# A change to a kernel

A Trainium2 kernel in raw Bass. Each change is traced through the code before it is run; then its result is given, and at the end why.

## The inputs

The reference program's inputs, by name, type and shape:

~~~text
x: float32 [8, 256, 512]
cond_2048: float32 [8, 512]
L0_cond_Wq: float32 [256, 256]
L0_cond_Wk: float32 [256, 256]
L0_cond_Wv: float32 [256, 256]
L0_cond_b: float32 [1]
L0_ffn_gate_W_packed: int32 [4096, 256]
L0_ffn_gate_scales: float32 [4096, 16]
L0_ffn_up_W_packed: int32 [4096, 256]
L0_ffn_up_scales: float32 [4096, 16]
L0_ffn_down_W_packed: int32 [512, 2048]
L0_ffn_down_scales: float32 [512, 128]
~~~

## The kernel

This version passes the check below. Parts that the changes do not touch are left out, as marked.

~~~python
from contextlib import ExitStack
import concourse.bass as bass
import numpy as np
from concourse import mybir
P = 128
B, C, T = 8, 256, 512
F = 4096
NHEAD, DH = 16, 16
CK = C // P
TT = T // P
BLOCK = 32
QUADS = NHEAD // 4
UNIT_HEADS = P // DH
HALF = 64
SLOTS = NHEAD // 2
SEED_ROW = 48
MAX_ROW = 51
STACK_ROWS = 53
SEED_Q = 1024.0
MASK_K = 32768.0
MAX_K = 16.0
SCORE_SCALE = DH ** -0.5
Y_SCALE = 64.0
W_SCALE = 64.0
I_SCALE = 64.0
CODE_SCALE = 2.0 ** 6
UNITS = F // P
GROUP = 4
CHUNKS = B * C // 512
PAIRS = UNITS // 2
FAST_PAIRS = (CHUNKS - 1) * PAIRS
GU_RING = 3
D_RING = 2 * GROUP
IN_RING = GROUP + 1
AHEAD_UNITS = 3
IN_A = (6, 3, 4)
IN_B = (5, 0, 1, 2)
BLOCKS = 7
A11, A12, A22, S3, S4, S1, S2 = range(BLOCKS)
B11, B21, B22, T1, T2, T3, T4 = range(BLOCKS)
PRODUCTS = ((A11, B11), (S2, T2), (A12, B21), (S1, T1), (S3, T3), (S4, B22), (A22, T4))
C12, C22, C11, C21 = range(4)
SOLO = 2
HALVED = 4
WORDS = 2 * P + 2 * P + 256
DQ_STEPS = 3
W_HALVES = 2
STACK_DMAS = 10
MAX_DMAS = 2
def build(nc, x, mask, bias, wq, wk, wv, packed, scales, out):
    f32, f16, f8, u32 = mybir.dt.float32, mybir.dt.float16, mybir.dt.float8e4, mybir.dt.uint32
    ALU, ACT, AX = mybir.AluOpType, mybir.ActivationFunctionType, mybir.AxisListType
    ctx = ExitStack()
    with ctx:
        def sb(name, shape, dt):
            return ctx.enter_context(nc.sbuf_tensor(name, shape, dt))
        def ps(name, shape, dt):
            return ctx.enter_context(nc.psum_tensor(name, shape, dt))
        def sem(name):
            return ctx.enter_context(nc.semaphore(name))
        ffn_y = sb("ffn_y", [P, 2, 2, BLOCKS, 2, C], f16)
        first_y = ffn_y[:, 1].rearrange("p a n k t -> p (a n k t)")
        y_hi, y_lo = (first_y[:, i * TT * 512:(i + 1) * TT * 512].rearrange("p (k t) -> p k t", k=TT) for i in range(2))
        spare = first_y[:, 2 * TT * 512:].bitcast(f32)
        s_sums = spare[:, 0:1024].rearrange("p (n w) -> p n w", n=2)
        dq_size = spare[:, 1024:1408].bitcast(u32).rearrange("p (a w) -> p a w", a=2)
        ffn_w = sb("ffn_w", [P, 2 * BLOCKS * 1024 + D_RING * 1024 + 2048], f16)
        slot = BLOCKS * 1024
        fast_w = ffn_w[:, 0:2 * slot].rearrange("p (s n a w) -> p s n a w", s=2, n=BLOCKS, a=2)
        d_ring = ffn_w[:, 2 * slot:2 * slot + D_RING * 1024].rearrange("p (s a w) -> p s a w", s=D_RING, a=2)
        last_w = ffn_w[:, 2 * slot + D_RING * 1024:]
        u2 = last_w[:, 0:1024].bitcast(f32).rearrange("p (m t) -> p m t", m=2)
        s_half = last_w.rearrange("p (n a w) -> p n a w", n=2, a=2)
        dq_w = ffn_w[:, 0:6144].bitcast(f32).rearrange("p (u h w) -> p u h w", u=2, h=3)
        dq_nibbles = [ffn_w[:, i * slot + 6144:i * slot + 6912].bitcast(u32).rearrange("p (a w) -> p a w", a=2)
                      for i in range(2)]
        gu_ring = ffn_w[:, slot:slot + 6144].rearrange("p (s h a w) -> p s h a w", s=GU_RING, h=2, a=2)
        fast_dram = nc.dram_tensor("fast_parts", [PAIRS, P, BLOCKS, 2, 512], f16, kind="Internal").ap()
        d_dram = nc.dram_tensor("down_parts", [PAIRS, P, 2, 2, 512], f16, kind="Internal").ap()
        big = sb("big", [P, 8192], f32)
        dq_scales = big[:, 0:2 * WORDS].rearrange("p (n w) -> p n w", n=2)
        dq_code = big[:, 2 * WORDS:2 * WORDS + WORDS // 2].bitcast(u32).rearrange("p (a w) -> p a w", a=2)
        p_exp = big[:, 2048:8192].rearrange("p (s e i q) -> p s e i q", s=3, e=2, i=2)
        p_new = big[:, 0:2048].rearrange("p (n e q) -> p n e q", n=2, e=2)
        p_half = big[:, 2048:8192].bitcast(f16).rearrange("p (s c e i q) -> p s c e i q", s=3, c=2, e=2, i=2)
        acc = sb("acc", [P, 4, T], f32)
        stack = NHEAD * T
        wide = sb("wide", [P, 3 * stack], f16)
        q_stack = wide[:, 0:stack].rearrange("p (b s q) -> p b s q", b=2, q=T)
        k_stack = wide[:, stack:2 * stack].rearrange("p (b s q) -> p b s q", b=2, q=T)
        v_words = TT * NHEAD * 32
        v_rows = wide[:, 2 * stack:2 * stack + 2 * v_words].bitcast(f32).rearrange(
            "p (u n d) -> p u n d", u=2, n=TT * UNIT_HEADS)
        v_half = wide[:, 2 * stack:2 * stack + 2 * v_words].rearrange(
            "p (u n c d) -> p u n c d", u=2, n=TT * UNIT_HEADS, c=2)
        parts = wide[:, 2 * stack + 2 * v_words:].rearrange("p (u n q) -> p u n q", u=2, q=T)
        qk = [[[parts[:, u, 2 * s + i, :] for i in range(2)] for u in range(2)] for s in range(2)]
        small = sb("small", [P, 2560], f32)
        x_in = small[:, 0:1024].rearrange("p (k t) -> p k t", k=CK)
        w_parts = [[small[:, 1024 + i * 512:1024 + (i + 1) * 512].bitcast(f16).rearrange(
            "p (e k o) -> p e k o", e=2, k=CK)[:, e] for e in range(2)] for i in range(3)]
        pair_c = sb("pair_c", [P, 2, 4, C], f32)
        gate_c, up_c = pair_c[:, 0], pair_c[:, 1]
        gelu = gate_c.rearrange("p (u n) t -> p u (n t)", u=2)
        inter = up_c[:, 0:2].rearrange("p n t -> p (n t)")
        av_sb = sb("av_sb", [P, T], f32)
        t_f = sb("t_f", [P, 4, 2, 64], f32)
        y_f = sb("y_f", [P, TT, 64], f32)
        y_rec = sb("y_rec", [P, TT, 4], f32)
        maxima = sb("maxima", [P, 2, 16], f32)
        max_rows = [sb("max_hi", [16, P], f16), sb("max_lo", [16, P], f16)]
        ident = sb("ident", [P, P], f32)
        any_key = sb("any_key", [P, B], f32)
        act_warm = sb("act_warm", [1, 1], f32)
        any_now = sb("any_now", [P, 1], f32)
# ... lines 116 to 128 left out
        any_dram = nc.dram_tensor("any_keys", [B, 1], f32, kind="Internal").ap()
        seed_dram = nc.dram_tensor("seed_rows", [B, 3, T], f16, kind="Internal").ap()
        qk_dram = nc.dram_tensor("qk_parts", [2, 4, DH, UNIT_HEADS, T], f16, kind="Internal").ap()
        psum = ps("psum", [P, 8, 512], f32)
        p_av, p_misc = psum[:, 6, :], psum[:, 7, :]
        def part_bank(n):
            return psum[:, 2 + n % 2, :]
        def score_bank(b, i):
            return 2 * i if b < SOLO else 0
        def out_bank(r):
            return psum[:, 2 + r % 2, :]
# ... lines 140 to 186 left out
        w_f_s = sem("w_f_s")
        w_hi_s = sem("w_hi_s")
        w_lo_s = sem("w_lo_s")
        s_f_s = sem("s_f_s")
# ... lines 191 to 197 left out
        fast_in = [sem("fast_in0"), sem("fast_in1")]
# ... lines 199 to 219 left out
        pool_spare = nc.gpsimd.alloc_register("pool_spare")
        block = ctx.enter_context(nc.Block())
        AHEAD = 10
        PLAN = (
# ... lines 224 to 232 left out
        SHARED_PLAN = (
# ... lines 234 to 242 left out
        WORK = ("Q0", "K0", "Q1", "K1", "V0", "V1")
# ... lines 244 to 263 left out
        def of_batch(b, g):
            return (b, g) if g < 4 else (b + 1, g - 4)
        def of_side(side, g):
            return side if g < 4 else 1 - side
        def head_of(g, e, i):
            return 8 * (g // 2) + 4 * e + 2 * (g % 2) + i
        def v_at(g, e, i, k):
            h = head_of(g, e, i)
            return h // UNIT_HEADS, UNIT_HEADS * k + h % UNIT_HEADS
        def attention():
            for b in range(B):
                yield b, 0, "any", None
                for g in range(QUADS):
                    for step, arg in plan(g, b == 0, b == B - 1, b >= SOLO):
                        yield b, g, step, arg
            for step in "| A2 | A3 | AO | | Y | YN | |".split():
                yield B, 0, step, None
        def pieces_after(r):
            if r < 2:
                return [(0, 0), (0, 1)] if r == 0 else []
            return [(r // 2, r % 2)] + ([(FAST_PAIRS // 2, 0), (FAST_PAIRS // 2, 1)] if r == FAST_PAIRS - 1 else [])
        def first_chunk():
            for u in range(UNITS):
                for step in ("G0", "G1", "G2", "G3", "U0", "U1", "U2", "U3"):
                    yield [("ffn", u, None, step, None)]
                if u >= GROUP and u % GROUP == 0:
                    for r in range(4):
                        for i in range(GROUP):
                            yield [("ffn", u, None, "D", (u // GROUP - 1, r, i))]
        def fast_chunk(c):
            for r in range(PAIRS * (c - 1), PAIRS * c):
                late = [("fast", r - 1, None, name, None) for name in ("gelu", "inter", "halves")] if r == 2 else []
                for n in range(len(PRODUCTS)):
                    for m in range(2):
                        yield late + [("fast", r, None, "product", (n, m))]
                        late = []
                steps = [(g, half, n, i) for g, half in pieces_after(r) for n in range(2) for i in range(GROUP)]
                for at, (g, half, n, i) in enumerate(steps):
                    late = [("fast", r, None, {2: "gelu", 4: "inter", 6: "halves"}[at], None)] if at in (2, 4, 6) else []
                    yield [("fast", r, None, "down", (g, half, n, i, at // GROUP))] + late
# ... lines 304 to 326 left out
        def wait_from(eng, sem, value):
            if not isinstance(value, int) or value > 0:
                eng.wait_ge(sem, value)
        def wait_apart(eng, spare, sem, value):
            eng.wait_ge(sem, value)
            eng.reg_mov(spare, 0)
        def half_slot(b, g, k):
            return (4 * (4 * b + g) + k) % 3
        def v_slice(u):
            return v_half[:, u]
        def group_free(eng, n):
            wait_from(eng, sum_mm, 4 * (n // GROUP - 1))
        def pair(value):
            return float(np.array([value, value], np.float16).view(np.float32)[0])
        def load_x(sp, b):
            sp.dma_start(x_in, x[b].rearrange("(k p) t -> p k t", p=P)).then_inc(x_loaded, 16)
        def load_unit(sp, n):
            wait_from(sp, w_f_s, n - 1)
            sp.dma_start(dq_nibbles[n % 2][:, 1], packed[n]).then_inc(dq_in[n % 2], 16)
            sp.dma_start(dq_scales[:, n % 2],
                         scales[n].unsqueeze(1).broadcast_to([8, 16, WORDS])).then_inc(dq_in[n % 2], 16)
        def spill_unit(sp, n):
            sp.wait_ge(w_lo_s, W_HALVES * n + W_HALVES)
            if n % 2 == 0:
                sp.dma_start(fast_dram[n // 2, :, A11:A12 + 1], gu_ring[:, n % GU_RING]).then_inc(gu_out[n % GU_RING], 16)
            else:
                sp.dma_start(fast_dram[n // 2, :, A22], gu_ring[:, n % GU_RING, 1]).then_inc(gu_out[n % GU_RING], 16)
            sp.dma_start(d_dram[n // 2, :, n % 2], d_ring[:, n % D_RING]).then_inc(d_out[n % D_RING], 16)
        def spill_sums(sp, p, i):
            sp.wait_ge(s_lo_s, 2 * p + i + 1)
            n = (S3, S1)[i]
            sp.dma_start(fast_dram[p, :, n:n + 2], s_half).then_inc(s_out, 16)
        def load_fast(sp, r):
            if r == 0:
                sp.wait_ge(w_lo_s, W_HALVES * UNITS)
                sp.wait_ge(s_lo_s, 2 * PAIRS - 1)
            elif r == 1:
                sp.wait_ge(up_mm, UNITS)
                for i in range(GU_RING):
                    sp.wait_ge(gu_out[i], 16 * len(range(i, UNITS, GU_RING)))
            else:
                sp.wait_ge(part_mm, len(PRODUCTS) * (r - 1))
            if r < PAIRS:
                sp.wait_ge(s_out, 32 * r + 32)
                for n in (2 * r, 2 * r + 1):
                    sp.wait_ge(gu_out[n % GU_RING], 16 * (n // GU_RING + 1))
            sp.dma_start(fast_w[:, r % 2], fast_dram[r % PAIRS]).then_inc(fast_in[r % 2], 16)
        def load_down(sp, r):
            if r < 2:
                sp.wait_ge(sum_mm, 4 * (UNITS // GROUP - 1))
            else:
                sp.wait_ge(piece_mm, 4 * (r // 2))
            if r < PAIRS:
                for n in (2 * r, 2 * r + 1):
                    sp.wait_ge(d_out[n % D_RING], 16 * (n // D_RING + 1))
            n = 2 * r % D_RING
            sp.dma_start(d_ring[:, n:n + 2], d_dram[r % PAIRS]).then_inc(d_in[r % 4], 16)
        def store_rows(sp, c, half):
            for i in range(2):
                r = 2 * half + i
                sp.wait_ge(piece_add, 32 * c + 2 * half + i + 1)
                sp.dma_start(out[(4 * c + r) * P:(4 * c + r + 1) * P, :], acc[:, r, :]).then_inc(stored[half], 16)
        def load_rows(sp, c, half):
            wait_from(sp, stored[half], 32 * c)
            n = 4 * c + 2 * half
            sp.dma_start(acc[:, 2 * half:2 * half + 2, :],
                         x.rearrange("b (k p) t -> p (b k) t", p=P)[:, n:n + 2, :]).then_inc(acc_in[half], 16)
        def store_qk(sp, b, u, side):
            sp.wait_ge(qk_lo, 4 * b + 2 * u + side + 1)
            for n in (2 * side, 2 * side + 1):
                sp.dma_start(qk_dram[u, n].rearrange("r h q -> h r q"), parts[:, u, n]).then_inc(qk_out[u], 16)
        def fill_half(eng, b, side, u, e):
            slots = slice(4 * u, 4 * u + 4)
            r, heads = HALF * e, slice(4 * e, 4 * e + 4)
            eng.dma_start(q_stack[r:r + 32, side, slots, :],
                          qk_dram[u, 0, :, heads].unsqueeze(1).broadcast_to([DH, 2, 4, T])).then_inc(stack_in[u], 16)
            eng.dma_start(q_stack[r + 32:r + 48, side, slots, :], qk_dram[u, 1, :, heads]).then_inc(stack_in[u], 16)
            eng.dma_start(k_stack[r:r + 32, side, slots, :],
                          qk_dram[u, 2:4, :, heads].rearrange("n d s q -> d n s q")).then_inc(stack_in[u], 16)
            eng.dma_start(k_stack[r + 32:r + 48, side, slots, :], qk_dram[u, 2, :, heads]).then_inc(stack_in[u], 16)
            eng.dma_start(k_stack[r + SEED_ROW:r + SEED_ROW + 3, side, slots, :],
                          seed_dram[b].unsqueeze(1).broadcast_to([3, 4, T])).then_inc(stack_in[u], 16)
        def fill_stack(sp, b, side, u, again):
            sp.wait_ge(qk_out[u], 64 * b + 64)
            if again:
                sp.wait_ge(score_mm, 32 * (b - 2) + 16 * u + 16)
            for e in range(2):
                fill_half(sp, b, side, u, e)
        def move_max(sp, b, side, g):
            sp.wait_ge(max_lo_s, 4 * b + g + 1)
            for i in range(2):
                sp.dma_start(q_stack[MAX_ROW + i::HALF, side, 2 * g:2 * g + 2, :].rearrange(
                    "e h (t q) -> e (h t) q", q=P), max_rows[i][:, :]).then_inc(max_in, 16)
        def weight_f(pool, n):
            pool.wait_ge(dq_step, DQ_STEPS * n + DQ_STEPS)
            wait_from(pool, w_lo_s, W_HALVES * (n - 1))
            wait_from(pool, s_lo_s, n - 1)
            wait_from(pool, s_f_s, 4 * ((n - 1) // 2))
            nc.gpsimd.tensor_tensor(dq_w[:, n % 2].rearrange("p h (e w) -> p e h w", e=2),
                                    dq_code.bitcast(f8).rearrange("p e (h w) -> p e h w", h=3),
                                    dq_scales[:, n % 2].rearrange("p (h w) -> p h w", h=3).unsqueeze(1).broadcast_to(
                                        [P, 2, 3, WORDS // 3]), ALU.mult).then_inc(w_f_s, 1)
        def weight_sums(pool, p):
            even, odd = dq_w[:, 0], dq_w[:, 1]
            pool.wait_ge(w_f_s, 2 * p + 2)
            wait_from(pool, s_lo_s, 2 * p)
            nc.gpsimd.tensor_tensor(s_sums[:, 0], odd[:, 0], odd[:, 1], ALU.add).then_inc(s_f_s, 1)
            wait_apart(pool, pool_spare, s_f_s, 4 * p + 1)
            nc.gpsimd.tensor_tensor(s_sums[:, 1], s_sums[:, 0], even[:, 0], ALU.subtract).then_inc(s_f_s, 1)
            pool.wait_ge(w_lo_s, W_HALVES * (2 * p + 1))
            wait_apart(pool, pool_spare, s_f_s, 4 * p + 2)
            nc.gpsimd.tensor_tensor(even[:, 0], even[:, 0], odd[:, 0], ALU.subtract).then_inc(s_f_s, 1)
            nc.gpsimd.tensor_tensor(even[:, 1], even[:, 1], s_sums[:, 1], ALU.subtract).then_inc(s_f_s, 1)
        def sums_of(i):
            return s_sums if i else dq_w[:, 0, 0:2]
        def sums_hi(act, p, i):
            act.wait_ge(s_f_s, 4 * p + 4)
            wait_from(act, s_out, 16 * (2 * p + i))
            nc.scalar.activation(s_half[:, :, 0], sums_of(i), ACT.Copy, scale=CODE_SCALE * W_SCALE).then_inc(s_hi_s, 1)
        def sums_lo(dve, p, i):
            dve.wait_ge(s_hi_s, 2 * p + i + 1)
            nc.vector.scalar_tensor_tensor(out=s_half[:, :, 1], in0=sums_of(i), scalar=CODE_SCALE * W_SCALE,
                                           in1=s_half[:, :, 0], op0=ALU.mult, op1=ALU.subtract).then_inc(s_lo_s, 1)
        def weight_hi(act, n):
            act.wait_ge(w_f_s, n + 1)
            if n >= GU_RING:
                act.wait_ge(up_mm, n - GU_RING + 1)
                act.wait_ge(gu_out[n % GU_RING], 16 * (n // GU_RING))
            nc.scalar.activation(gu_ring[:, n % GU_RING, :, 0], dq_w[:, n % 2, 0:2], ACT.Copy,
                                 scale=CODE_SCALE * W_SCALE).then_inc(w_hi_s, 1)
            if n >= D_RING:
                group_free(act, n)
                act.wait_ge(d_out[n % D_RING], 16 * (n // D_RING))
            nc.scalar.activation(d_ring[:, n % D_RING, 0], dq_w[:, n % 2, 2], ACT.Copy,
                                 scale=CODE_SCALE * W_SCALE).then_inc(w_hi_s, 1)
        def weight_lo(dve, n):
            dve.wait_ge(w_hi_s, W_HALVES * n + 1)
            nc.vector.scalar_tensor_tensor(out=gu_ring[:, n % GU_RING, :, 1], in0=dq_w[:, n % 2, 0:2],
                                           scalar=CODE_SCALE * W_SCALE, in1=gu_ring[:, n % GU_RING, :, 0],
                                           op0=ALU.mult, op1=ALU.subtract).then_inc(w_lo_s, 1)
            dve.wait_ge(w_hi_s, W_HALVES * n + 2)
            nc.vector.scalar_tensor_tensor(out=d_ring[:, n % D_RING, 1], in0=dq_w[:, n % 2, 2],
                                           scalar=CODE_SCALE * W_SCALE, in1=d_ring[:, n % D_RING, 0],
                                           op0=ALU.mult, op1=ALU.subtract).then_inc(w_lo_s, 1)
        def decode(dve, n, k):
            done, nibbles = DQ_STEPS * n, dq_nibbles[n % 2]
            if k == 0:
                dve.wait_ge(dq_in[n % 2], 32 * (n // 2) + 32)
                nc.vector.tensor_scalar(nibbles[:, 0], nibbles[:, 1], 4, None,
                                        ALU.logical_shift_left).then_inc(dq_step, 1)
            elif k == 1:
                dve.wait_ge(dq_step, done + 1)
                nc.vector.tensor_scalar(dq_size, nibbles, 2, 0x1C1C1C1C, ALU.logical_shift_right,
                                        ALU.bitwise_and).then_inc(dq_step, 1)
            else:
                dve.wait_ge(dq_step, done + 2)
                wait_from(dve, w_f_s, n)
                nc.vector.scalar_tensor_tensor(out=dq_code, in0=nibbles, scalar=0x80808080, in1=dq_size,
                                               op0=ALU.bitwise_and, op1=ALU.bitwise_or).then_inc(dq_step, 1)
        @block.sync
        def _(sp):
            load_x(sp, 0)
            for i, w in enumerate((wq, wk, wv)):
                sp.dma_start(w_proj[i], w.rearrange("(k p) o -> p k o", p=P)).then_inc(proj_in[i], 16)
            sp.wait_ge(dve_own, 2)
            sp.dma_start(any_dram, any_b).then_inc(any_out, 16)
            sp.wait_ge(setup, 4)
            sp.wait_ge(fixed, 2)
            sp.dma_start(seed_dram, seed).then_inc(seed_out, 16)
            store_qk(sp, 0, 0, 0)
            sp.wait_ge(seed_out, 16)
            sp.wait_ge(qk_out[0], 64)
            fill_half(sp, 0, 0, 0, 0)
# ... lines 500 to 559 left out
        def _(pool):
# ... lines 561 to 571 left out
            def quad_of(y, g):
                return y[:, :, g // 2 * P:g // 2 * P + P].rearrange(
                    "p t (e l c) -> p t e l c", e=2, l=2)[:, :, :, g % 2, :]
            def block_of(c, part, n, many):
                return ffn_y[:, (c + 1) % 2, part, n:n + many].rearrange("p n k t -> p (n k) t")
            def split_y(b, g):
                q, c = 4 * b + g, b // 2
                wait_apart(pool, pool_spare, y_norm, q + 1)
                if b % 2 and c:
                    split_sums(c, q, g)
# ... lines 582 to 586 left out
                if c == 2:
                    pool.wait_ge(up_mm, UNITS)
                    pool.wait_ge(s_lo_s, 2 * PAIRS)
                elif c == 3:
                    pool.wait_ge(part_mm, len(PRODUCTS) * PAIRS)
                f = y_f[:, :, :].rearrange("p t (e c) -> p t e c", e=2)
                nc.gpsimd.tensor_copy(hi, f).then_inc(y_hi_s, 1)
                wait_apart(pool, pool_spare, y_hi_s, q + 1)
                nc.gpsimd.tensor_tensor(lo, f, hi, ALU.subtract).then_inc(y_lo_s, 1)
            def split_sums(c, q, g):
                done = 8 * (4 * (c - 1) + g)
# ... lines 598 to 601 left out
                t_hi, t_lo = (quad_of(block_of(c, part, T1, 4), g) for part in range(2))
                nc.gpsimd.tensor_tensor(t[0], f12, b11[0], ALU.subtract).then_inc(t_step, 1)
                nc.gpsimd.tensor_tensor(t[2], f22, f12, ALU.subtract).then_inc(t_step, 1)
                wait_apart(pool, pool_spare, t_step, done + 1)
                nc.gpsimd.tensor_tensor(t[0], t[0], b11[1], ALU.subtract).then_inc(t_step, 1)
                nc.gpsimd.tensor_copy(b22[0], f22).then_inc(t_step, 1)
                wait_apart(pool, pool_spare, t_step, done + 3)
                nc.gpsimd.tensor_tensor(t[1], f22, t[0], ALU.subtract).then_inc(t_step, 1)
                wait_apart(pool, pool_spare, t_step, done + 5)
                nc.gpsimd.tensor_tensor(t[3], b21[0], t[1], ALU.subtract).then_inc(t_step, 1)
                nc.gpsimd.tensor_tensor(b22[1], f22, b22[0], ALU.subtract).then_inc(t_step, 1)
                wait_apart(pool, pool_spare, t_step, done + 6)
                nc.gpsimd.tensor_tensor(t[3], t[3], b21[1], ALU.add).then_inc(t_step, 1)
                wait_apart(pool, pool_spare, t_step, done + 8)
                nc.gpsimd.tensor_copy(t_hi, sums).then_inc(y_hi_s, 1)
                wait_apart(pool, pool_spare, y_hi_s, 4 * (2 * c + 1) + g + 1)
                nc.gpsimd.tensor_tensor(t_lo, sums, t_hi, ALU.subtract).then_inc(y_lo_s, 1)
            def x_low(b):
                pool.wait_ge(x_hi_s, b + 1)
                nc.gpsimd.tensor_tensor(x_parts[1][:, :, :], x_in, x_parts[0][:, :, :],
                                        ALU.subtract).then_inc(x_lo_s, 1)
            def p_high(b, g, k, i):
                kk = 4 * (4 * b + g) + k
                pool.wait_ge(av_done, kk - 2)
                wait_apart(pool, pool_spare, exp_done, 2 * kk + i + 1)
                nc.gpsimd.tensor_copy(p_half[:, half_slot(b, g, k), 0, :, i], p_new[:, i]).then_inc(p_hi_s, 1)
            def clear_v(u):
                wait_apart(pool, pool_spare, av_done, 16 * (HALVED - 1) + 8 * u + 8)
                nc.gpsimd.memset(v_slice(u)[:, :, 0, DH:32], 0.0).then_inc(v_cleared, 1)
                wait_apart(pool, pool_spare, v_cleared, u + 1)
                nc.gpsimd.memset(v_slice(u)[:, :, 0, DH:DH + 1], 1.0 / Y_SCALE).then_inc(v_summed, 1)
            x_low(0)
            def inter_low(u):
                wait_apart(pool, pool_spare, in_hi_s, u + 1)
                nc.gpsimd.tensor_tensor(in_lo[:, u % IN_RING, :], inter, in_hi[:, u % IN_RING, :],
                                        ALU.subtract).then_inc(in_lo_s, 1)
            def mix_part(r, n):
                if n == 3:
                    pool.wait_ge(part_sum, 4 * r + 1)
                    wait_apart(pool, pool_spare, part_kept, 3 * r + 2)
                    nc.gpsimd.tensor_tensor(pair_c[:, :, C12], pair_c[:, :, C12], u2, ALU.add).then_inc(part_mix, 1)
                    return
# ... lines 644 to 649 left out
                pool.wait_ge(part_mix, 3 * r + 1)
                wait_apart(pool, pool_spare, part_kept, 3 * r + 3)
                nc.gpsimd.tensor_tensor(pair_c[:, :, C22], pair_c[:, :, C12], pair_c[:, :, C21], ALU.add).then_inc(part_mix, 1)
                wait_apart(pool, pool_spare, part_mix, 3 * r + 2)
                nc.gpsimd.tensor_tensor(pair_c[:, :, C21], pair_c[:, :, C21], u2, ALU.add).then_inc(part_mix, 1)
            def pair_low(r):
                for i, (n, at) in enumerate(((C11, IN_A[r % 3]), (C12, IN_B[r % 4]))):
                    wait_apart(pool, pool_spare, pair_hi, 2 * r + i + 1)
                    nc.gpsimd.tensor_tensor(in_lo[:, at, :], up_c[:, n:n + 2].rearrange("p n t -> p (n t)"),
                                            in_hi[:, at, :], ALU.subtract).then_inc(pair_lo, 1)
            for kind, b, g, step, arg in schedule():
                if kind == "ffn":
                    u = b
                    if step == "G1" and u:
                        inter_low(u - 1)
                    elif step == "U0" and u + AHEAD_UNITS < UNITS:
                        weight_f(pool, u + AHEAD_UNITS)
                    elif step == "U1" and u % 2 == 0 and u + AHEAD_UNITS < UNITS:
                        weight_sums(pool, u // 2 + 1)
                elif kind == "fast":
                    if (b, step, arg) == (0, "product", (1, 0)):
                        inter_low(UNITS - 1)
                    elif step == "product" and arg in ((3, 1), (4, 1)):
                        mix_part(b, arg[0])
                    elif step == "halves":
                        pair_low(b)
                elif step == "YN":
                    split_y(*((b, g - 1) if g else (b - 1, 3)))
                elif step == "XH":
                    x_low(b + 1)
                elif step[0] == "S" and b >= HALVED:
# ... lines 681 to 688 left out
        def _(act):
            def qk_part(b, side, u, first, bank):
                n = 4 * b + 2 * u + side
                if not first:
                    act.wait_ge(qk_out[u], 64 * b)
                    if side == 0 and u == 0:
                        act.wait_ge(any_set, b + 1)
                act.wait_ge(qk_proj, n + 1)
                scale = (1.0 if first else 1.0 / W_SCALE) if side else any_now[:, :]
                nc.scalar.activation(qk[side][u][0], bank, ACT.Copy, scale=scale).then_inc(qk_hi, 1)
            def v_part(b, u, first, scale):
                act.wait_ge(v_proj, 2 * b + u + 1)
                if not first:
                    act.wait_ge(av_done, 16 * (b - 1) + 8 * u + 8)
                if b >= HALVED:
                    nc.scalar.activation(v_slice(u)[:, :, 0, 0:DH],
                                         p_misc.rearrange("p (n d) -> p n d", d=DH),
                                         ACT.Copy, scale=scale).then_inc(v_hi_s, 1)
                    return
                nc.scalar.activation(v_rows[:, u, :, 0:DH], p_misc.rearrange("p (n d) -> p n d", d=DH),
                                     ACT.Copy, scale=scale).then_inc(v_ready, 1)
            def x_high(b):
                act.wait_ge(x_loaded, 16 * b + 16)
                wait_from(act, v_proj, 2 * b)
                nc.scalar.copy(x_parts[0][:, :, :], x_in).then_inc(x_hi_s, 1)
            def max_part(b, g, first):
                q = 4 * b + g
                act.wait_ge(max_t, q + 1)
                if not (first and g == 0):
                    act.wait_ge(max_in, 16 * MAX_DMAS * q)
                nc.scalar.activation(max_rows[0][:, :], p_misc[0:16, 0:P], ACT.Copy,
                                     scale=-1.0 / MAX_K).then_inc(max_hi_s, 1)
# ... lines 721 to 741 left out
            def copy_av(q):
                act.wait_ge(av_done, 4 * q + 4)
                wait_from(act, y_t, q)
                nc.scalar.copy(av_sb[:, :], p_av).then_inc(av_out, 1)
            def gelu_part(u):
                act.wait_ge(gate_mm, u + 1)
                wait_from(act, inter_s, u - 1)
                nc.scalar.activation(gelu[:, u % 2, :], psum[:, 2, :], ACT.Gelu_apprx_tanh,
                                     scale=1.0 / (Y_SCALE * W_SCALE)).then_inc(gelu_s, 1)
            def inter_high(u):
                act.wait_ge(inter_s, u + 1)
                if u >= IN_RING:
                    act.wait_ge(sum_mm, 4 * ((u - IN_RING) // GROUP + 1))
                nc.scalar.copy(in_hi[:, u % IN_RING, :], inter).then_inc(in_hi_s, 1)
            def keep_part(r, n):
                act.wait_ge(part_mm, len(PRODUCTS) * r + n + 1)
                if r == 0:
                    act.wait_ge(inter_s, UNITS)
                    act.wait_ge(in_lo_s, UNITS)
                else:
                    act.wait_ge(pair_inter, r)
                    act.wait_ge(pair_lo, 2 * r - 1 if n == 0 else 2 * r)
                nc.scalar.copy(pair_c[:, :, {0: C11, 3: C12, 4: C21}[n]],
                               part_bank(len(PRODUCTS) * r + n).rearrange("p (m t) -> p m t", m=2)).then_inc(part_kept, 1)
            def pair_gelu_part(r):
                act.wait_ge(part_sum, 4 * r + 4)
                nc.scalar.activation(gate_c, gate_c, ACT.Gelu_apprx_tanh, scale=1.0 / (Y_SCALE * W_SCALE)).then_inc(pair_gelu, 1)
            def pair_high(r):
                act.wait_ge(pair_inter, r + 1)
                for n, at, used in (
                        (C11, IN_A[r % 3], 4 * ((r - 3) // 2) + 6), (C12, IN_B[r % 4], 4 * ((r - 4) // 2) + 8)):
                    if r:
                        act.wait_ge(piece_mm, max(4, used))
                    nc.scalar.copy(in_hi[:, at, :], up_c[:, n:n + 2].rearrange("p n t -> p (n t)")).then_inc(pair_hi, 1)
            for kind, b, g, step, arg in schedule():
                if kind == "ffn":
                    u = b
                    if step == "G0" and u:
                        inter_high(u - 1)
                    elif step == "G1" and AHEAD_UNITS <= u + AHEAD_UNITS - 1 < UNITS:
                        weight_hi(act, u + AHEAD_UNITS - 1)
                    elif step == "G3":
                        gelu_part(u)
                    elif step == "G2" and 0 < u < UNITS - 1:
                        sums_hi(act, (u + 1) // 2, 1 - u % 2)
                    continue
                if kind == "fast":
                    if step == "halves":
                        pair_high(b)
                    elif step == "gelu":
                        pair_gelu_part(b)
                    elif step == "product":
                        n, m = arg
                        if (b, n, m) == (0, 0, 0):
                            inter_high(UNITS - 1)
                        if m and n in (0, 3, 4):
                            keep_part(b, n)
                    continue
                q, first = 4 * b + g, b == 0
                if step[0] == "S":
# ... lines 802 to 804 left out
                    if (b, g, k, i) == (HALVED, 0, 0, 0):
                        act.wait_ge(w_f_s, UNITS)
                    bank = score_bank(b, i)
                    if b >= HALVED:
# ... lines 809 to 835 left out
        def _(dve):
# ... lines 837 to 842 left out
            nc.vector.reduce_max(any_b, mask_b, AX.X).then_inc(dve_own, 1)
            nc.vector.tensor_scalar(mask_s, mask_b, 1.0, MASK_K, ALU.subtract, ALU.mult).then_inc(dve_own, 1)
            nc.vector.tensor_scalar(bias_s, bias_b, 1.0 / (SCORE_SCALE * SEED_Q), None, ALU.mult).then_inc(dve_own, 1)
            dve.wait_ge(dve_own, 3)
# ... lines 847 to 850 left out
            dve.wait_ge(dve_own, 6)
            nc.vector.tensor_tensor(bias_lo, bias_s, bias_hi, ALU.subtract).then_inc(dve_own, 1)
            nc.vector.tensor_scalar(mask_s, mask_b, 0.0, None, ALU.mult).then_inc(dve_own, 1)
            dve.wait_ge(dve_own, 8)
            nc.vector.tensor_scalar(seed[:, 1, :], mask_s, bias_hi, None, ALU.add).then_inc(setup, 1)
            nc.vector.tensor_scalar(seed[:, 2, :], mask_s, bias_lo, None, ALU.add).then_inc(setup, 1)
            def qk_part(b, side, u, bank, first):
                n = 4 * b + 2 * u + side
                dve.wait_ge(qk_hi, n + 1)
                scale = (1.0 if first else 1.0 / W_SCALE) if side else any_now[:, :]
                nc.vector.scalar_tensor_tensor(out=qk[side][u][1], in0=bank, scalar=scale, in1=qk[side][u][0],
                                               op0=ALU.mult, op1=ALU.subtract).then_inc(qk_lo, 1)
            def reduce_maximum(b, g, n):
                q = 4 * b + g
                if n == 0:
                    wait_from(dve, max_t, q - 1)
                dve.wait_ge(max_mm, 16 * q + n + 1)
                column = 8 * (n % 2) + n // 2
                nc.vector.reduce_max(maxima[:, g % 2, column:column + 1], psum[:, 4 + n % 2, :], AX.X).then_inc(max_red, 1)
            def reduce_pair(b, g, n, bank):
                q = 4 * b + g
                if n == 0:
                    wait_from(dve, max_t, q - 1)
                dve.wait_ge(max_mm, 16 * q + n + 2)
                nc.vector.reduce_max(maxima[:, g % 2, n // 2:n // 2 + 9:8], psum[:, bank:bank + 2, :],
                                     AX.X).then_inc(max_red, 2)
            def max_part(b, g):
                q = 4 * b + g
                dve.wait_ge(max_hi_s, q + 1)
                nc.vector.scalar_tensor_tensor(out=max_rows[1][:, :], in0=p_misc[0:16, 0:P], scalar=-1.0 / MAX_K,
                                               in1=max_rows[0][:, :], op0=ALU.mult,
                                               op1=ALU.subtract).then_inc(max_lo_s, 1)
            def normalise(q):
                dve.wait_ge(y_t, q + 1)
                nc.vector.reciprocal(y_rec[:, :, :], y_rows[:, :, :, DH]).then_inc(y_rec_s, 1)
                dve.wait_ge(y_rec_s, q + 1)
                wait_from(dve, y_lo_s, q)
                nc.vector.tensor_tensor(y_f[:, :, :].rearrange("p k (h d) -> p k h d", h=4), y_rows[:, :, :, 0:DH],
                                        y_rec[:, :, :].unsqueeze(3).broadcast_to([P, TT, 4, DH]),
                                        ALU.mult).then_inc(y_norm, 1)
# ... lines 891 to 893 left out
            for i in range(3):
                dve.wait_ge(wp_hi_s, i + 1)
                nc.vector.scalar_tensor_tensor(out=w_parts[i][1], in0=w_proj[i], scalar=W_SCALE, in1=w_parts[i][0],
                                               op0=ALU.mult, op1=ALU.subtract).then_inc(wp_lo_s, 1)
            for n in range(0, 16, 2):
                reduce_pair(0, 0, n, 4 - n % 4)
# ... lines 900 to 905 left out
            def inter_part(u):
                dve.wait_ge(gelu_s, u + 1)
                dve.wait_ge(up_mm, u + 1)
                wait_from(dve, in_lo_s, u)
                nc.vector.scalar_tensor_tensor(out=inter, in0=psum[:, 3, :],
                                               scalar=I_SCALE / (Y_SCALE * W_SCALE),
                                               in1=gelu[:, u % 2, :], op0=ALU.mult, op1=ALU.mult).then_inc(inter_s, 1)
            def add_rows(j, r):
                dve.wait_ge(sum_mm, 4 * j + r + 1)
                if j == 0:
                    dve.wait_ge(acc_in[r // 2], 16)
                else:
                    dve.wait_ge(acc_add, 4 * (j - 1) + r + 1)
                nc.vector.scalar_tensor_tensor(out=acc[:, r, :], in0=out_bank(r), scalar=1.0 / (I_SCALE * W_SCALE),
                                               in1=acc[:, r, :], op0=ALU.mult, op1=ALU.add).then_inc(acc_add, 1)
            def sum_part(r, n):
# ... lines 922 to 925 left out
                if n == 1:
                    dve.wait_ge(part_kept, 3 * r + 1)
                    if r == 0:
                        dve.wait_ge(s_out, 32 * PAIRS)
                    else:
                        dve.wait_ge(part_mix, 3 * r)
# ... lines 932 to 937 left out
            def pair_inter_part(r):
                dve.wait_ge(pair_gelu, r + 1)
                dve.wait_ge(part_sum, 4 * r + 4)
                dve.wait_ge(part_mix, 3 * r + 3)
                nc.vector.scalar_tensor_tensor(out=up_c, in0=up_c, scalar=I_SCALE / (Y_SCALE * W_SCALE),
                                               in1=gate_c, op0=ALU.mult, op1=ALU.mult).then_inc(pair_inter, 1)
            def add_piece(r, g, half, piece):
                n, row = 4 * g + 2 * half + piece, 2 * half + piece
                dve.wait_ge(piece_mm, n + 1)
                if g == 0:
                    dve.wait_ge(acc_add, 4 * (UNITS // GROUP - 1))
                elif (g - 1) % 8 == 0:
                    dve.wait_ge(acc_in[half], 16 * ((g - 1) // 8 + 2))
                else:
                    dve.wait_ge(piece_add, n - 3)
                nc.vector.scalar_tensor_tensor(out=acc[:, row, :], in0=part_bank(r + 1 - piece), scalar=1.0 / (I_SCALE * W_SCALE),
                                               in1=acc[:, row, :], op0=ALU.mult, op1=ALU.add).then_inc(piece_add, 1)
            def p_low(b, g, k, i):
                kk = 4 * (4 * b + g) + k
                dve.wait_ge(p_hi_s, 2 * (kk - 16 * HALVED) + i + 1)
                dve.wait_ge(av_done, kk - 2)
                slot = p_half[:, half_slot(b, g, k), :, :, i]
                nc.vector.tensor_tensor(slot[:, 1], p_new[:, i], slot[:, 0], ALU.subtract).then_inc(p_lo_s, 1)
            def v_low(b, u):
                dve.wait_ge(v_hi_s, 2 * (b - HALVED) + u + 1)
                nc.vector.scalar_tensor_tensor(out=v_slice(u)[:, :, 1, 0:DH],
                                               in0=p_misc.rearrange("p (n d) -> p n d", d=DH),
                                               scalar=1.0 / W_SCALE, in1=v_slice(u)[:, :, 0, 0:DH],
                                               op0=ALU.mult, op1=ALU.subtract).then_inc(v_ready, 1)
            late = None
            for kind, b, g, step, arg in schedule():
                if kind == "attention" and (step[0] == "S" and b >= HALVED or (b, step) == (B, "A2")):
                    if late:
                        p_low(*late)
                    late = (b, g, int(step[1]), int(step[2])) if step[0] == "S" else None
                if kind == "ffn":
                    u, n = b, b + AHEAD_UNITS
                    if step[0] == "G" and step[1] in "012" and n < UNITS:
                        decode(dve, n, int(step[1]))
                    elif step == "G3" and AHEAD_UNITS <= n - 1 < UNITS:
                        weight_lo(dve, n - 1)
                    elif step == "U3":
                        inter_part(u)
                    elif step == "U0" and 0 < u < UNITS - 1:
                        sums_lo(dve, (u + 1) // 2, 1 - u % 2)
                    elif step == "D" and arg[2] == GROUP - 1:
                        add_rows(arg[0], arg[1])
                elif kind == "fast":
                    if step == "inter":
                        pair_inter_part(b)
                    elif step == "product" and arg in ((1, 1), (2, 1), (5, 1), (6, 1)):
                        sum_part(b, arg[0])
                    elif step == "down" and arg[3] == GROUP - 1:
                        add_piece(b, *arg[0:3])
                elif step == "any":
                    if b < B - 1:
                        nc.vector.tensor_copy(any_now[:, :], any_key[:, b + 1:b + 2]).then_inc(any_set, 1)
                elif step == "m":
                    if b < SOLO:
                        reduce_maximum(*of_batch(b, arg[0]), arg[1])
# ... lines 998 to 1011 left out
                elif step in ("c2", "c4") and b < SOLO:
                    sums_lo(dve, 0, int(step[1]) // 2 - 1)
        @block.tensor
        def _(pe):
            def first_qk(side, u, bank):
                for k in range(CK):
                    last = nc.tensor.matmul(bank, w_proj[side][:, k, u * P:(u + 1) * P], x_in[:, k, :],
                                            start=(k == 0), stop=(k == CK - 1))
                last.then_inc(qk_proj, 1)
            def first_v():
                for t in range(TT):
                    for k in range(CK):
                        last = nc.tensor.matmul(p_misc[:, t * P:(t + 1) * P], x_in[:, k, t * P:(t + 1) * P],
                                                w_proj[2][:, k, 0:P], start=(k == 0), stop=(k == CK - 1))
                last.then_inc(v_proj, 1)
            def project_qk(side, u, k):
                for n, (i, j) in enumerate(((0, 0), (0, 1), (1, 0))):
                    last = nc.tensor.matmul(p_misc, w_parts[side][i][:, k, u * P:(u + 1) * P], x_parts[j][:, k, :],
                                            start=(k == 0 and n == 0), stop=(k == CK - 1 and n == 2))
                if k == CK - 1:
                    last.then_inc(qk_proj, 1)
            def project_v(u, i):
                for t in (2 * i, 2 * i + 1):
                    for k in range(CK):
                        for n, (a, c) in enumerate(((0, 0), (0, 1), (1, 0))):
                            last = nc.tensor.matmul(p_misc[:, t * P:(t + 1) * P], x_parts[a][:, k, t * P:(t + 1) * P],
                                                    w_parts[2][c][:, k, u * P:(u + 1) * P],
                                                    start=(k == 0 and n == 0), stop=(k == CK - 1 and n == 2))
                if i == 1:
                    last.then_inc(v_proj, 1)
            def max_tile(b, side, g, n, bank):
                if n == 0:
                    pe.wait_ge(stack_in[g // 2], 16 * STACK_DMAS * b + 16 * STACK_DMAS)
                e, i, t = n % 2, n // 8, n // 2 % 4
                rows, s = slice(HALF * e, HALF * e + MAX_ROW), 2 * g + i
                nc.tensor.matmul(psum[:, bank + e, :], q_stack[rows, side, s, t * P:(t + 1) * P],
                                 k_stack[rows, side, s, :], start=True, stop=True).then_inc(max_mm, 1)
            def early_tile(g, n):
                if (g, n) == (0, 2):
                    pe.wait_ge(qk_lo, 4)
                if n % 2 == 0:
                    wait_from(pe, max_red, 16 * g + n - 2)
                max_tile(0, 0, g, n, 4 - n // 2 % 2 * 2)
            def lone_tile(b, side, g, n):
                pe.wait_ge(max_red, 16 * (4 * b + g) + n - 1)
                max_tile(b, side, g, n, 4)
            def tile_pair(b, side, g, n):
                pe.wait_ge(max_red, 16 * (4 * b + g) + n)
                max_tile(b, side, g, n, 4)
                max_tile(b, side, g, n + 1, 4)
            def transpose_maxima(b, g):
                pe.wait_ge(max_red, 16 * (4 * b + g) + 16)
                nc.tensor.transpose(p_misc[0:16, 0:P], maxima[:, g % 2, :], ident[:, :]).then_inc(max_t, 1)
            def scores(b, side, g, k, i):
                n = 8 * (4 * b + g) + 2 * k + i
                if k == 0 and i == 0:
                    pe.wait_ge(max_in, 16 * MAX_DMAS * (4 * b + g) + 16 * MAX_DMAS)
                wait_from(pe, exp_done, n - 1 if b < SOLO else n)
                for e in range(2):
                    rows, s = slice(HALF * e, HALF * e + STACK_ROWS), 2 * g + i
                    last = nc.tensor.matmul(psum[:, score_bank(b, i) + e, :], k_stack[rows, side, s, k * P:(k + 1) * P],
                                            q_stack[rows, side, s, :], start=True, stop=True)
                last.then_inc(score_mm, 1)
# ... lines 1075 to 1104 left out
            def transpose_y(q):
                pe.wait_ge(av_out, q + 1)
                for t in range(TT):
                    last = nc.tensor.transpose(p_av[:, t * P:(t + 1) * P], av_sb[:, t * P:(t + 1) * P], ident[:, :])
                last.then_inc(y_t, 1)
# ... lines 1110 to 1123 left out
            def three_products(dst, u, m, k):
                w = [gu_ring[:, u % GU_RING, k // 2, a, (2 * (k % 2) + m) * P:(2 * (k % 2) + m + 1) * P] for a in range(2)]
                nc.tensor.matmul(dst, w[0], y_hi[:, k], start=(k == 0), stop=False)
                nc.tensor.matmul(dst, w[0], y_lo[:, k], start=False, stop=False)
                return nc.tensor.matmul(dst, w[1], y_hi[:, k], start=False, stop=(k == TT - 1))
            def wait_bank(u, used, freed):
                if u > GROUP and u % GROUP == 1:
                    pe.wait_ge(acc_add, 4 * (u // GROUP - 1) + used + 3)
                else:
                    wait_from(pe, freed, u)
            def gate(u, k):
                if k == 0:
                    if u == 0:
                        pe.wait_ge(y_lo_s, 8)
                    pe.wait_ge(w_lo_s, W_HALVES * u + W_HALVES)
                    wait_bank(u, 0, gelu_s)
                last = three_products(psum[:, 2, :], u, 0, k)
                if k == TT - 1:
                    last.then_inc(gate_mm, 1)
            def up(u, k):
                if k == 0:
                    wait_bank(u, 1, inter_s)
                last = three_products(psum[:, 3, :], u, 1, k)
                if k == TT - 1:
                    last.then_inc(up_mm, 1)
# ... lines 1149 to 1165 left out
            def pieces_to(r):
                return 4 if r < 2 else 4 + 2 * (r - 1)
            def part_free(r, n):
                if r == 0 and n < 2:
                    pe.wait_ge((gelu_s, inter_s)[n], UNITS)
                elif r == 2 and n < 2:
                    pe.wait_ge(part_sum, 4 * r - 1 + n)
                elif n < 2:
                    pe.wait_ge(piece_add, pieces_to(r - 1) - 1 + n)
                elif n in (3, 4):
                    pe.wait_ge(part_sum, 4 * r + {3: 1, 4: 2}[n])
                else:
                    pe.wait_ge(part_kept, 3 * r + {2: 1, 5: 2, 6: 3}[n])
# ... lines 1179 to 1278 left out
def by_parity(a, axis):
    shape = a.shape
    a = a.reshape(*shape[:axis], shape[axis] // 256, 128, 2, *shape[axis + 1:])
    return a.swapaxes(axis + 1, axis + 2).reshape(shape)
def kernel(**inputs):
# ... lines 1284 to 1287 left out
    def ffn_units(gate, up, down):
        r = gate.shape[0] // 2
        gu = np.stack([a.reshape(2, r, F // P, P).transpose(2, 1, 0, 3) for a in (gate, up)], axis=3).reshape(F // P, r, 4 * P)
        d = down.reshape(F // 256, r, 2, 256).transpose(0, 2, 1, 3).reshape(F // P, r, 256)
        return np.ascontiguousarray(np.concatenate([gu, d], axis=2))
# ... lines 1293 to 1307 left out
    args = {k: nc.dram_tensor(k, v.shape, mybir.dt.from_np(v.dtype), kind="ExternalInput").ap()
            for k, v in arrays.items()}
    out = nc.dram_tensor("out", (B * C, T), mybir.dt.float32, kind="ExternalOutput").ap()
# ... lines 1311 to 1315 left out
~~~

## The check

Each version is built for the chip and then run in the instruction-level simulator with its race detector on. The run must end, and the outputs must be finite and agree with the reference within bounds. A version can fail by a data race, a semaphore race, a deadlock, NaN or inf, wrong values, a read of memory that it has not written, or a refusal by the build. The simulator fills memory that was never written with NaN and refuses most reads of bytes that still belong to an earlier tile.

## Change 1, to the kernel above

~~~diff
--- before.py
+++ after.py
@@ -79,7 +79,8 @@
         d_dram = nc.dram_tensor("down_parts", [PAIRS, P, 2, 2, 512], f16, kind="Internal").ap()
         big = sb("big", [P, 8192], f32)
         dq_scales = big[:, 0:2 * WORDS].rearrange("p (n w) -> p n w", n=2)
-        dq_code = big[:, 2 * WORDS:2 * WORDS + WORDS // 2].bitcast(u32).rearrange("p (a w) -> p a w", a=2)
+        dq_code = [code.rearrange("p (a w) -> p a w", a=2) for code in (
+            big[:, 2 * WORDS:2 * WORDS + WORDS // 2].bitcast(u32), sb("dq_code", [P, WORDS // 2], u32)[:, :])]
         p_exp = big[:, 2048:8192].rearrange("p (s e i q) -> p s e i q", s=3, e=2, i=2)
         p_new = big[:, 0:2048].rearrange("p (n e q) -> p n e q", n=2, e=2)
         p_half = big[:, 2048:8192].bitcast(f16).rearrange("p (s c e i q) -> p s c e i q", s=3, c=2, e=2, i=2)
@@ -423,24 +424,24 @@
             wait_from(pool, s_lo_s, n - 1)
             wait_from(pool, s_f_s, 4 * ((n - 1) // 2))
             nc.gpsimd.tensor_tensor(dq_w[:, n % 2].rearrange("p h (e w) -> p e h w", e=2),
-                                    dq_code.bitcast(f8).rearrange("p e (h w) -> p e h w", h=3),
+                                    dq_code[n % 2].bitcast(f8).rearrange("p e (h w) -> p e h w", h=3),
                                     dq_scales[:, n % 2].rearrange("p (h w) -> p h w", h=3).unsqueeze(1).broadcast_to(
                                         [P, 2, 3, WORDS // 3]), ALU.mult).then_inc(w_f_s, 1)
         def weight_sums(pool, p):
             even, odd = dq_w[:, 0], dq_w[:, 1]
             pool.wait_ge(w_f_s, 2 * p + 2)
             wait_from(pool, s_lo_s, 2 * p)
+            wait_apart(pool, pool_spare, w_lo_s, W_HALVES * (2 * p + 1))
+            nc.gpsimd.tensor_tensor(even[:, 0], even[:, 0], odd[:, 0], ALU.subtract).then_inc(s_f_s, 1)
+            wait_apart(pool, pool_spare, s_f_s, 4 * p + 1)
+            nc.gpsimd.tensor_tensor(s_sums[:, 1], odd[:, 1], even[:, 0], ALU.subtract).then_inc(s_f_s, 1)
+            wait_apart(pool, pool_spare, s_f_s, 4 * p + 2)
+            nc.gpsimd.tensor_tensor(even[:, 1], even[:, 1], s_sums[:, 1], ALU.subtract).then_inc(s_f_s, 1)
             nc.gpsimd.tensor_tensor(s_sums[:, 0], odd[:, 0], odd[:, 1], ALU.add).then_inc(s_f_s, 1)
-            wait_apart(pool, pool_spare, s_f_s, 4 * p + 1)
-            nc.gpsimd.tensor_tensor(s_sums[:, 1], s_sums[:, 0], even[:, 0], ALU.subtract).then_inc(s_f_s, 1)
-            pool.wait_ge(w_lo_s, W_HALVES * (2 * p + 1))
-            wait_apart(pool, pool_spare, s_f_s, 4 * p + 2)
-            nc.gpsimd.tensor_tensor(even[:, 0], even[:, 0], odd[:, 0], ALU.subtract).then_inc(s_f_s, 1)
-            nc.gpsimd.tensor_tensor(even[:, 1], even[:, 1], s_sums[:, 1], ALU.subtract).then_inc(s_f_s, 1)
         def sums_of(i):
             return s_sums if i else dq_w[:, 0, 0:2]
         def sums_hi(act, p, i):
-            act.wait_ge(s_f_s, 4 * p + 4)
+            act.wait_ge(s_f_s, 4 * p + 3 + i)
             wait_from(act, s_out, 16 * (2 * p + i))
             nc.scalar.activation(s_half[:, :, 0], sums_of(i), ACT.Copy, scale=CODE_SCALE * W_SCALE).then_inc(s_hi_s, 1)
         def sums_lo(dve, p, i):
@@ -480,8 +481,8 @@
                                         ALU.bitwise_and).then_inc(dq_step, 1)
             else:
                 dve.wait_ge(dq_step, done + 2)
-                wait_from(dve, w_f_s, n)
-                nc.vector.scalar_tensor_tensor(out=dq_code, in0=nibbles, scalar=0x80808080, in1=dq_size,
+                wait_from(dve, w_f_s, n - 1)
+                nc.vector.scalar_tensor_tensor(out=dq_code[n % 2], in0=nibbles, scalar=0x80808080, in1=dq_size,
                                                op0=ALU.bitwise_and, op1=ALU.bitwise_or).then_inc(dq_step, 1)
         @block.sync
         def _(sp):
@@ -662,7 +663,7 @@
                     u = b
                     if step == "G1" and u:
                         inter_low(u - 1)
-                    elif step == "U0" and u + AHEAD_UNITS < UNITS:
+                    elif step == ("U2" if u % 2 else "U0") and u + AHEAD_UNITS < UNITS:
                         weight_f(pool, u + AHEAD_UNITS)
                     elif step == "U1" and u % 2 == 0 and u + AHEAD_UNITS < UNITS:
                         weight_sums(pool, u // 2 + 1)
@@ -782,8 +783,10 @@
                         weight_hi(act, u + AHEAD_UNITS - 1)
                     elif step == "G3":
                         gelu_part(u)
-                    elif step == "G2" and 0 < u < UNITS - 1:
-                        sums_hi(act, (u + 1) // 2, 1 - u % 2)
+                    elif step == "U0" and u % 2 and u < UNITS - 1:
+                        sums_hi(act, (u + 1) // 2, 0)
+                    elif step == "G2" and u and u % 2 == 0 and u < UNITS - 1:
+                        sums_hi(act, u // 2, 1)
                     continue
                 if kind == "fast":
                     if step == "halves":
@@ -978,8 +981,10 @@
                         weight_lo(dve, n - 1)
                     elif step == "U3":
                         inter_part(u)
-                    elif step == "U0" and 0 < u < UNITS - 1:
-                        sums_lo(dve, (u + 1) // 2, 1 - u % 2)
+                    elif step == "U1" and u % 2 and u < UNITS - 1:
+                        sums_lo(dve, (u + 1) // 2, 0)
+                    elif step == "U0" and u and u % 2 == 0 and u < UNITS - 1:
+                        sums_lo(dve, u // 2, 1)
                     elif step == "D" and arg[2] == GROUP - 1:
                         add_rows(arg[0], arg[1])
                 elif kind == "fast":
~~~

### Trace

1. Hunks in order.
 - `dq_code` becomes a list of two: the old slice of `big`, and a new buffer `sb("dq_code", [P, WORDS // 2], u32)`.
 - `weight_f` reads `dq_code[n % 2]`.
 - `weight_sums` reorders its four Pool operations on `dq_w` and `s_sums`. It touches `s_f_s` and `w_lo_s`.
 - `sums_hi` waits for `4 * p + 3 + i`.
 - `decode` step 2 waits for `w_f_s` at `n - 1` and writes `dq_code[n % 2]`.
 - Pool: `weight_f` for odd `u` moves from U0 to U2.
 - ACT: `sums_hi(p, 0)` moves from G2 to U0 of odd `u`.
 - DVE: `sums_lo(p, 0)` moves from U0 to U1 of odd `u`.

2. Shapes of the two code buffers. WORDS is 256 + 256 + 256 = 768, so `WORDS // 2` is 384 words, split as [2, 192]. As `f8` that is [2, 768], then "p e h w" with h = 3 and w = 256, matching `dq_w` viewed as [2, 3, 256]. Entry 0 covers `big` 1536 to 1920, below 2048. Both entries have the same dtype and shape, so DVE bit operations and the Pool read get the same operand kind. The Trainium skill's GPSIMD page bars Pool only from PSUM; both entries are SBUF.

3. Space. The addition is 1536 bytes per partition. The printed buffers up to `any_key` come to about 192,700 bytes, but lines 116 to 128 are left out, and others, such as `in_hi` and `in_lo`, are declared or aliased out of view. A full total cannot be formed. The growth is small.

4. Is `dq_code[n % 2]` overwritten before `weight_f(n - 2)` has read it? `wait_from(dve, w_f_s, n - 1)` means `weight_f` 0 to n-2 have finished. For n = 0 and 1 the value is -1 and 0, so the wait is skipped and both buffers are fresh. For n = 2 it waits for 1, which is `weight_f(0)`; n = 31 waits for 30, which covers `weight_f(29)`. Is it written before being read? `pool.wait_ge(dq_step, DQ_STEPS * n + DQ_STEPS)` requires all three steps of n. Closed.

5. `dq_size` stays single while decode may now run further ahead. Step 1 of n+1 waits for `dq_step` at 3(n+1)+1, which includes step 2 of n, its last reader. The nibble slot and the scale slot for n are refilled only after `wait_from(sp, w_f_s, n - 1)`, so `weight_f(n - 2)`, and through it `decode(n - 2)`, is complete. Neither buffer needed the removed ordering.

6. `big` is reused by `p_new`. Does entry 0 collide with attention? For `b >= HALVED` the first exponential waits `act.wait_ge(w_f_s, UNITS)`, so every weight read of `dq_code` is over. Entry 1 is its own allocation.

7. Algebra of `weight_sums`. Formerly s0 = odd0 + odd1, s1 = s0 - even0, even0' = even0 - odd0, even1' = even1 - s1. Now even0' = even0 - odd0, s1 = odd1 - even0' = odd1 + odd0 - even0, even1' = even1 - s1, s0 = odd0 + odd1. These are the same four values up to fp32 rounding.

8. Ordering inside it. The first operation writes `even[:, 0]` in place; its readers are `weight_hi(2p)` and `weight_lo(2p)`. The wait for `w_lo_s` at 2(2p+1) covers both `weight_lo` instructions of unit 2p, each of which follows its `weight_hi`. For p = 1 that is 6, units 0 to 2. The second operation reads even0' after `s_f_s` 4p+1. The third reads s1 after 4p+2. The fourth reads only `odd` and writes `s_sums[:, 0]`; old readers of `s_sums` are done through `wait_from(pool, s_lo_s, 2 * p)`. The Pool read-after-write hazard between Q7 cores, which the skill's GPSIMD page warns of, is met by a semaphore wait at both dependent pairs.

9. Can 4p+3 be met by the wrong increment, since operations three and four have no wait between them? Each core starts N+1 after finishing its share of N, and an instruction completes when all eight cores signal, as the skill's GPSIMD page states. Therefore the fourth cannot complete before the third. At 4p+3, `even` 0 and 1 are final, which is exactly what `sums_of(0)` reads. At 4p+4, `s_sums` is complete for `sums_of(1)`. The next pair's increments come only behind `s_lo_s` at 2(p+1).

10. Does `weight_f` still protect what the reordered sums use? For n = 2p+2 it overwrites `even`: `s_lo_s` at n-1 = 2p+1 needs `sums_lo(p, 0)`, whose `sums_hi` needed `s_f_s` 4p+3, after all writes of `even` and after s1's read of it. The fourth operation does not touch `even`. For n = 2p+3 it overwrites `odd`: `s_f_s` at 4 * ((2p+2)//2) = 4p+4 includes the fourth operation, now the last reader of `odd` among the four. This place looked exposed, and the existing wait covers it.

11. `s_half` writes. `sums_hi(p, i)` still waits for `s_out` at 16(2p+i), and `sums_lo` for `s_hi_s` at 2p+i+1. On both engines the order stays (p,0) then (p,1): u = 2p-1, then u = 2p. First trip: u = 1 gives (1,0) and u = 2 gives (1,1). Last: u = 29 gives (15,0) and u = 30 gives (15,1). No pair is dropped, and the `elif` tests are not caught by earlier branches.

12. Deadlock at odd u = 2p-1, taking u = 5, p = 3. Pool at U2 runs `weight_f(8)`, which needs `s_lo_s` 7, `sums_lo(3, 0)`, at DVE U1 of u = 5. That needs ACT `sums_hi(3, 0)` at U0, now behind `gelu_part(5)`, which needs `gate_mm` 6 and `inter_s` 4. Gate 5 needs `w_lo_s` 12, produced by `weight_lo(5)` at u = 3. `sums_hi(3, 0)` needs `s_f_s` 15 from `weight_sums(3)`, Pool U1 of u = 4. All of these come earlier. Before U1, DVE runs `decode(8)`, which needs `w_f_s` 7, and `weight_lo(7)`, which needs `weight_hi(7)` at ACT G1; `weight_f(7)` ran at U0 of u = 4.

13. Consumers of the delayed `weight_f(8)` include `weight_hi(8)` at G1 of u = 6, and `weight_sums(4)` at U1 of u = 6, behind `weight_f(9)` at U0. Both are later. At even u = 6, `weight_f(9)` needs `s_lo_s` 8, `sums_lo(3, 1)` at DVE U0, fed by ACT G2; `weight_sums(4)` needs `w_lo_s` 18, `weight_lo(8)` at DVE G3. At the end, u = 27 gives n = 30 and u = 28 gives n = 31. No cycle appears.

14. The SP order of `spill_sums` against `load_unit` is in lines 500 to 559, left out. In the printed code `sums_lo(p, 0)` still follows the same decode and precedes the same `weight_f`, and its new dependence, gate 2p-1, needs weights prepared two units earlier. `schedule` is also left out; the moves stay within one unit.

15. Weighing. No fault follows from the printed lines. The riskiest new access is the late read of `odd` by `s_sums[:, 0]`, closed by `wait_from(pool, s_f_s, 4 * ((n - 1) // 2))`; next is the early overwrite of `dq_code`, closed by `w_f_s` at n-1. Remaining doubt lies in the unseen space total and the SP order. The forecast is that the version passes.

Verdict before the run: it passes the check (chance of passing: 90 in 100).

### Result

The version failed with a data race.

~~~text
RaceCondition: Single-core race (core 0)
WRITE(ffn_w) without proper synchronization with prior op READ(ffn_w) which is Pool instruction #196, but this WRITE is only synchronized with Pool instructions through #195. The current op is SDMA packets on HWDGE queue of SP (qSPDynamicHW) engines 0,1,2,3,4,5,6,7,8,9,10,11,12,13,14,15 (#308 on engine 0).
Prior Instruction I-1539 :  PL TensorTensor out=[dt.float32@ffn_y_set+5632:[[7168, 128], [1, 512]]] in=[dt.float32@ffn_w_set+1536:[[12288, 128], [1, 512]], dt.float32@ffn_w_set+2048:[[12288, 128], [1, 512]]] op=AluOpType.add  update:S[s_f_s]++1
Current Instruction I-506 :  SP DMACopy wait:S[gu_out1]>=16 out=[dt.float16@ffn_w_set:[[24576, 128], [1, 7168]]] in=[dt.float16@fast_parts_set:[[7168, 128], [1, 7168]]] queue=qSPDynamicHW mode=Copy oob_is_err=True cce_op=AluOpType.bypass single_packet=False ant_dge_precooked=True  update:S[fast_in0]+=16
~~~

## Trying a fix

The current op, I-506, is `load_fast(0)`: it writes `fast_w[:, 0]`, elements 0 to 7168 of `ffn_w`, over `dq_w`. The prior op, I-1539 (Pool #196), adds `odd[:, 0]` and `odd[:, 1]`, at float32 offsets 1536 and 2048, into `s_sums[:, 0]`. `load_fast` waits for `s_lo_s` at `2 * PAIRS - 1` = 31, hence `sums_lo(15, 0)`. Its `sums_hi` once needed `s_f_s` 64; `4 * p + 3 + i` lowered that to 63, while the reorder made this read the 64th increment. Only Pool through #195 is covered. SP must wait for `s_f_s` at 4 * PAIRS. That keeps the early `sums_hi(p, 0)`, and avoids waiting for `sums_lo(15, 1)`. Other printed reuses are covered: `weight_f` waits for 4p+4 before overwriting `odd`, and `split_y` waits for `s_lo_s` 32.

~~~diff
--- before.py
+++ after.py
@@ -362,4 +362,5 @@
                 sp.wait_ge(w_lo_s, W_HALVES * UNITS)
                 sp.wait_ge(s_lo_s, 2 * PAIRS - 1)
+                sp.wait_ge(s_f_s, 4 * PAIRS)
             elif r == 1:
                 sp.wait_ge(up_mm, UNITS)
~~~

Sixteen pairs raise `s_f_s` four times each, so 64 is its final value and includes Pool's last read of `odd`. The existing `s_lo_s` wait already implies 63, and the fourth Pool operation has no further wait, so no cycle is added. `split_sums` has similar waits on `t_step` with a later Pool increment uncounted, which supports the 4p+3 wait. A second hidden race in left-out lines is the remaining risk; passing is likely. Chance of passing: 90 in 100.

The patched version passed the check.

The run confirms that waiting for the 64th `s_f_s` increment removes the reported race and brings no deadlock; it does not prove the patched version on a chip, where it was not run. The patch cures the fault without added excess order. The load gives up only its overlap with the last add, and the whole of change 1 stays. The printed lines show no other place to mend.

## Why change 1 failed

The rule comes from the code and the message: a DMA must wait for another engine's last read of its target, itself or through another wait. Before change 1, `sums_hi(act, 15, 0)` waited for all four Pool steps of pair 15, so the load's wait on `s_lo_s` brought that order with it.

On a chip nothing printed orders the pair, so the hazard is genuine. The add probably finishes during the ACT and DVE work that precedes the load; not run.

The trace in hindsight. Step 10 failed. It called the fourth operation "now the last reader of `odd`" and then tested only `weight_f`, finding that "the existing wait covers it". It assumed that later `weight_f` calls are the only writers of those bytes. After pair 15 there is no later `weight_f`; the next writer is `load_fast(sp, 0)`, which no step visited. The printed layout showed the alias: `fast_w` and `dq_w` both begin at `ffn_w` 0.

Step 9 treated the new threshold only from the side of what `sums_of(i)` reads, without asking who depended on it transitively. Step 15 repeated the error by closing the late `odd` read with the `weight_f` wait. Step 14 looked at SP only through `spill_sums` and `load_unit`. The counts recomputed in steps 4, 8, 12 and 13 hold.

To carry over. When a change lowers a wait's threshold or moves a buffer's last read later, follow every later wait that relied on the old threshold transitively. Check the final trip against the next owner of the aliased bytes, not only against the loop's own next writer.
